# A change to a kernel

A Trainium2 kernel in raw Bass. Each change is traced through the code before it is run; then its result is given, and at the end why.

## The inputs

The reference program's inputs, by name, type and shape:

~~~text
x: float32 [16, 128, 256]
ctx_1024: float32 [16, 128, 256]
L0_attn_in_proj_w: float32 [5, 256, 640]
L0_attn_conv_w: float32 [5, 512, 4]
L0_attn_conv_b: float32 [5, 512]
L0_attn_out_proj_w: float32 [5, 512, 256]
L0_attn_ssm_ln_g: float32 [5, 256]
L0_attn_ssm_ln_b: float32 [5, 256]
L0_attn_wq: float32 [256, 1024]
L0_attn_wk: float32 [256, 1024]
L0_attn_wv: float32 [256, 1024]
L0_attn_wo: float32 [1024, 256]
L0_attn_attn_ln_g: float32 [256]
L0_attn_attn_ln_b: float32 [256]
L0_xattn_W_q: float32 [256, 256]
L0_xattn_b_q: float32 [256]
L0_xattn_W_k: float32 [256, 256]
L0_xattn_b_k: float32 [256]
L0_xattn_W_v: float32 [256, 256]
L0_xattn_b_v: float32 [256]
L0_xattn_W_o: float32 [256, 256]
L0_xattn_b_o: float32 [256]
L0_ffn_router_kernel_DE: float32 [256, 8]
L0_ffn_kernel_gating_EDF: float32 [8, 256, 512]
L0_ffn_kernel_up_EDF: float32 [8, 256, 512]
L0_ffn_kernel_down_EFD: float32 [8, 512, 256]
L1_attn_Wq: float32 [256, 256]
L1_attn_Wk: float32 [256, 256]
L1_attn_Wv: float32 [256, 256]
L1_xattn_inv_scale_factor: float32 [1, 1]
L1_xattn_ln1_w: float32 [256]
L1_xattn_ln1_b: float32 [256]
L1_xattn_ln2_w: float32 [256]
L1_xattn_ln2_b: float32 [256]
L1_xattn_ln3_w: float32 [256]
L1_xattn_ln3_b: float32 [256]
L1_xattn_ln4_w: float32 [256]
L1_xattn_ln4_b: float32 [256]
L1_ffn_rhs: float32 [256, 256]
~~~

## The kernel

This version passes the check below. Parts that the changes do not touch are left out, as marked.

~~~python
from contextlib import ExitStack
import concourse.bass as bass
from concourse import mybir
F32 = mybir.dt.float32
F32R = mybir.dt.float32r
BF16 = mybir.dt.bfloat16
I32 = mybir.dt.int32
U32 = mybir.dt.uint32
ALU = mybir.AluOpType
ACT = mybir.ActivationFunctionType
AX = mybir.AxisListType
P = 128
SEQS = 16
D = 256
KD = D // P
GS = 4
GROUPS = SEQS // GS
GT = GS * P
# ... lines 19 to 22 left out
TAPS = 4
SSM_LAYERS = 5
EPS = 1e-5
BANK = 512
# ... lines 27 to 31 left out
def stage_load_and_norm(nc, ctx, io, mem):
    X, ACTV, ACT_T, ident, neghalf = mem["x"], mem["act"], mem["act_t"], mem["ident"], mem["neghalf"]
    sem = lambda name: mem["sems"](name)
    x_loaded = [sem(f"n0_x_loaded{g}") for g in range(GROUPS)]
# ... lines 36 to 45 left out
    psum, stats, mv, ve = mem["psum"], mem["stats"], mem["mv"], mem["ve"]
    with nc.Block() as block:
# ... lines 48 to 54 left out
        def _(pool):
# ... lines 56 to 60 left out
            for t in (ident, mem["ident_bf"]):
                pool.affine_select(out=t[:, :], in_=t[:, :], compare_op=ALU.not_equal, fill=1.0, base=0,
                                   pattern=[[-1, P]], channel_multiplier=1).then_inc(consts_ready, 1)
# ... lines 64 to 102 left out
        def _(pe):
            pe.wait_ge(consts_ready, 4)
            for h in range(SEQS // 2):
# ... lines 106 to 108 left out
                for s in range(2):
                    for k in range(KD):
                        col = k * D + s * P
# ... lines 112 to 121 left out
def split_w_in(pool, mem, layer, in_use=None):
# ... lines 123 to 130 left out
def stage_ssm(nc, ctx, io, mem):
    ACTV, ACT_T, ident, neghalf, psum = mem["act"], mem["act_t"], mem["ident"], mem["neghalf"], mem["psum"]
# ... lines 133 to 135 left out
    sb = lambda name, shape: ctx.enter_context(nc.sbuf_tensor(name, shape, F32))
    sem = lambda name: mem["sems"]("s_" + name)
# ... lines 138 to 174 left out
    LAST = SSM_LAYERS - 1
# ... lines 176 to 180 left out
    with nc.Block() as block:
# ... lines 182 to 201 left out
        def _(pe):
# ... lines 203 to 269 left out
            def layer_steps(layer):
                first, last = layer_is(layer, 0), layer_is(layer, LAST)
# ... lines 272 to 281 left out
        def _(act):
            def front(layer, g, first=False):
# ... lines 284 to 291 left out
                for c in range(KI):
# ... lines 293 to 295 left out
                    nc.scalar.activation(conv[:, c, :], XS(c)[:, :], ACT.Identity, bias=conv_b[:, c:c + 1],
                                         scale=conv_w[:, c, TAPS - 1:TAPS]).then_inc(tap_last, 1)
# ... lines 298 to 319 left out
            def layer_steps(layer):
                first, last = layer_is(layer, 0), layer_is(layer, LAST)
# ... lines 322 to 340 left out
        def _(dve):
# ... lines 342 to 389 left out
            def layer_steps(layer):
                first, last = layer_is(layer, 0), layer_is(layer, LAST)
# ... lines 392 to 455 left out
def stage_self_attention(nc, ctx, io, mem):
    X, ACTV, ACT_T, ident, neghalf, psum = mem["x"], mem["act"], mem["act_t"], mem["ident"], mem["neghalf"], mem["psum"]
    sb = lambda name, shape, dt=F32: ctx.enter_context(nc.sbuf_tensor("a_" + name, shape, dt))
    sem = lambda name: mem["sems"]("a_" + name)
# ... lines 460 to 470 left out
    neg_max, total, inv = (sb(name, [P, 4, 4]) for name in ("neg_max", "total", "inv"))
# ... lines 472 to 498 left out
    Y = lambda U: psum[6 + U % 2][:, 0:D]
# ... lines 500 to 508 left out
    with nc.Block() as block:
        @block.tensor
        def _(pe):
# ... lines 512 to 531 left out
            for m in range(LAST_TICK + 1):
# ... lines 533 to 560 left out
                if 0 <= t < TICKS and t % 2 == 1:
                    G, octet, s, _ = place(t)
                    U = t // 2
# ... lines 564 to 590 left out
        def _(act):
# ... lines 592 to 600 left out
            for m in range(LAST_TICK + 1):
# ... lines 602 to 613 left out
                if unit:
                    U = unit[0]
# ... lines 616 to 623 left out
        def _(dve):
# ... lines 625 to 638 left out
            for m in range(LAST_TICK + 1):
# ... lines 640 to 652 left out
                if unit:
                    U = unit[0]
# ... lines 655 to 705 left out
EXPERTS = 8
# ... lines 707 to 712 left out
CHOICES = 2
SLOT_TILES = CHOICES * SEQS + EXPERTS - 1
def norm_state(nc, ctx, mem, name, width):
    norm = {"width": width, "neghalf": mem["neghalf"]}
    for what, shape in (("stats", [P, width, 6]), ("mv", [P, width, 2]), ("ve", [P, width])):
        norm[what] = ctx.enter_context(nc.sbuf_tensor(f"{name}_{what}", shape, F32))
# ... lines 719 to 741 left out
XHEAD = D // HEADS
HPC = P // XHEAD
ROWT = 32
TILES = P // ROWT
def stage_cross_attention(nc, ctx, io, mem):
    X, ident, neghalf, psum = mem["x"], mem["ident"], mem["neghalf"], mem["psum"]
    sb = lambda name, shape, dt=F32: ctx.enter_context(nc.sbuf_tensor("x_" + name, shape, dt))
    sem = lambda name: mem["sems"]("x_" + name)
# ... lines 750 to 768 left out
    neg_max, total, inv = (sb(name, [P, 2, TILES, 4]) for name in ("neg_max", "total", "inv"))
# ... lines 770 to 787 left out
    Y = lambda b: psum[6 + b % 2][:, D:2 * D]
# ... lines 789 to 799 left out
        G, i = divmod(m, GROUP_TICKS)
        return [(G + 1, JOB_TICKS.index(i))] if G < GROUPS - 1 and i in JOB_TICKS else []
    with nc.Block() as block:
# ... lines 803 to 828 left out
        def _(pool):
# ... lines 830 to 832 left out
            for r in range(TILES):
# ... lines 834 to 836 left out
                pool.affine_select(out=sel[rows, 0:1], in_=sel[rows, 0:1], compare_op=ALU.is_ge, fill=1.0,
                                   base=-XHEAD, pattern=[[1, 1]], channel_multiplier=1).then_inc(setup, 1)
                pool.wait_ge(setup, 2 * r + 1)
                pool.affine_select(out=sel[rows, 1:2], in_=sel[rows, 1:2], compare_op=ALU.is_ge, fill=1.0,
                                   base=XHEAD - 1, pattern=[[1, 1]], channel_multiplier=-1).then_inc(setup, 1)
# ... lines 842 to 895 left out
        def _(dve):
# ... lines 897 to 901 left out
            def job(G, j):
                kind, k = divmod(j, KD)
# ... lines 904 to 980 left out
        def _(act):
            def job(G, j):
                kind, k = divmod(j, KD)
# ... lines 984 to 987 left out
                elif kind == 3:
                    act.wait_ge(q_ready, n + 1)
                    act.activation(q_t[:, G % 2, k, :], JOB[k][:, :], ACT.Identity, bias=bq_scaled[:, k:k + 1],
                                   scale=XHEAD ** -0.5).then_inc(q_copied, 1)
# ... lines 992 to 1023 left out
        def _(pe):
            def job(G, j):
                kind, k = divmod(j, KD)
# ... lines 1027 to 1063 left out
            for m in range(LAST_TICK + 1):
# ... lines 1065 to 1090 left out
                if b is not None:
# ... lines 1092 to 1098 left out
                    for i in range(4):
                        c, par = divmod(i, 2)
                        for r in range(TILES):
                            rows = slice(r * ROWT, (r + 1) * ROWT)
# ... lines 1103 to 1107 left out
                if b is not None:
# ... lines 1109 to 1112 left out
                    for k in range(KD):
                        mm = product(pe, Y(b), [x[:, k, :] for x in o_t], [x[:, k, :] for x in wo], k == 0, k == KD - 1)
                    mm.then_inc(y_ready, 1)
                for G, j in jobs_at(m):
                    job(G, j)
def stage_experts(nc, ctx, io, mem):
# ... lines 1119 to 1126 stand in the diff
    z_t = sb("z_t", [P, KD, SEQS * P])
    table = lambda name: sb(name, [P, SEQS, EXPERTS])
# ... lines 1129 to 1151 stand in the diff
    rows_t = sb("rows_t", [P, 2, KD, P])
# ... lines 1153 to 1160 stand in the diff
    reached_ready, token_seq, token_lane = sem("reached_ready"), sem("token_seq"), sem("token_lane")
    hot_ready, sum_ready = sem("hot_ready"), sem("sum_ready")
    index_ready, weights_at_ready = sem("index_ready"), sem("weights_at_ready")
    gathered = [sem(f"gathered{i}") for i in range(3)]
    y_sent = [sem(f"y_sent{i}") for i in range(3)]
    zt_ready, zt_copied = sem("zt_ready"), sem("zt_copied")
    gate_ready, up_ready, silu_ready, h_ready = sem("gate_ready"), sem("up_ready"), sem("silu_ready"), sem("h_ready")
    ht_ready, ht_copied = sem("ht_ready"), sem("ht_copied")
    down_ready, y_copied = sem("down_ready"), sem("y_copied")
# ... lines 1170 to 1181 stand in the diff
            sp.dma_start(router[:, :], io["router_laid"]).then_inc(r_loaded, 16)
            for G in range(GROUPS):
                sp.wait_ge(z_act, 2 * G + 2)
# ... lines 1185 to 1200 stand in the diff
            pool.memset(earlier[:, :], 1.0).then_inc(made, 1)
            pool.memset(before_e[:, :, :], float(P)).then_inc(made, 1)
            pool.wait_ge(made, 1)
            pool.affine_select(out=earlier[:, :], in_=earlier[:, :], compare_op=ALU.is_ge, fill=0.0, base=-1,
                               pattern=[[1, P]], channel_multiplier=-1).then_inc(consts, 1)
            pool.wait_ge(made, 2)
            pool.affine_select(out=before_e[:, :, :], in_=before_e[:, :, :], compare_op=ALU.is_ge, fill=0.0, base=-1,
                               pattern=[[1, EXPERTS], [-1, EXPERTS]], channel_multiplier=0).then_inc(consts, 1)
            numbers(fills[:, :], [[P, SEQS]]).then_inc(consts, 1)
            numbers(lane[:, :], [[1, P]]).then_inc(consts, 1)
# ... lines 1211 to 1228 stand in the diff
                pe.wait_ge(z_act, 2 * G + 2)
                pe.wait_ge(z_dve, 2 * G + 2)
                if G == GROUPS - 1:
# ... lines 1232 to 1238 left out
            for G in range(GROUPS):
                pe.wait_ge(tr_act, G + 1)
                pe.wait_ge(tr_dve, G + 1)
                for b in range(G * GS, (G + 1) * GS):
                    for k in range(KD):
                        mm = pe.matmul(LOGIT[:, b, :], z_t[:, k, b * P:(b + 1) * P], router[:, k * EXPERTS:(k + 1) * EXPERTS],
                                       start=(k == 0), stop=(k == KD - 1))
            mm.then_inc(logit_ready, 1)
            pe.wait_ge(consts, CONSTS)
# ... lines 1248 to 1255 left out
            pe.wait_ge(token_seq, 1)
            pe.wait_ge(token_lane, 1)
            for n in range(CHOICES * SEQS):
                pe.wait_ge(hot_ready, n // HOTS_AT_ONCE + 1)
# ... lines 1260 to 1316 left out
        def _(act):
            for e in range(EXPERTS_EARLY + 2, EXPERTS):
                mem["load_expert"](act, e)
            act.wait_ge(shift_ready, 1)
            for G in range(GROUPS):
                for b in range(G * GS, (G + 1) * GS, 2):
                    act.activation(z[:, b, :], X[:, b, :], ACT.Identity, bias=shift[:, b:b + 1],
                                   scale=mem["ve"][:, b:b + 1]).then_inc(z_act, 1)
            for G in range(GROUPS):
                act.wait_ge(tr_ready, G * KD + 1)
                act.activation(z_t[:, 0, G * GT:(G + 1) * GT], TR(G, 0)[:, :], ACT.Copy).then_inc(tr_act, 1)
            act.wait_ge(route_exp, 1)
            act.activation(prob[:, :, :], logit[:, :, :], ACT.Exp).then_inc(route_done, 1)
            act.wait_ge(consts, CONSTS)
            act.wait_ge(reached_ready, 1)
            act.activation(token[:, :, 1, :], reached[:, :, :], ACT.Copy, scale=lane_no[:, 0:1]).then_inc(token_lane, 1)
            act.wait_ge(route_exp, 2)
            act.activation(col["e"][:, :], col["gap"][:, :], ACT.Exp).then_inc(route_done, 1)
            def copy_rows(t):
# ... lines 1336 to 1338 left out
                act.activation(rows_t[:, t % 2, :, :], ZT.rearrange("p (k t) -> p k t", k=KD), ACT.Copy).then_inc(zt_copied, 1)
# ... lines 1340 to 1342 left out
                    act.wait_ge(h_ready, t - 1)
                act.activation(gate[:, t % 2, :], GATE[t % 2][:, :], ACT.Silu).then_inc(silu_ready, 1)
            def copy_y(t):
# ... lines 1346 to 1352 stand in the diff
                    silu(t)
                if t + 1 < SLOT_TILES:
                    copy_rows(t + 1)
# ... lines 1356 to 1358 left out
        def _(dve):
            count = [0]
            def then(op):
                count[0] += 1
                op.then_inc(route_step, 1)
                dve.wait_ge(route_step, count[0])
            wide = lambda name: col[name][:, :].unsqueeze(2).broadcast_to([P, SEQS, EXPERTS])
            def normalise(G):
                for b in range(G * GS + 1, (G + 1) * GS, 2):
                    dve.tensor_scalar(z[:, b, :], X[:, b, :], mem["mv"][:, b, 0:1], mem["ve"][:, b:b + 1],
                                      ALU.subtract, ALU.mult).then_inc(z_dve, 1)
            def copy_turned(G):
                dve.wait_ge(tr_ready, G * KD + 2)
                dve.tensor_copy(z_t[:, 1, G * GT:(G + 1) * GT], TR(G, 1)[:, :]).then_inc(tr_dve, 1)
# ... lines 1373 to 1380 left out
            dve.scalar_tensor_tensor(out=shift[:, :], in0=mem["mv"][:, :, 0], scalar=-1.0, in1=mem["ve"][:, :],
                                     op0=ALU.mult, op1=ALU.mult).then_inc(shift_ready, 1)
# ... lines 1383 to 1391 left out
            dve.wait_ge(consts, CONSTS)
            then(dve.tensor_reduce(col["max"][:, :], LOGIT, AX.X, ALU.max))
            dve.tensor_tensor(logit[:, :, :], LOGIT, wide("max"), ALU.subtract).then_inc(route_exp, 1)
            dve.wait_ge(route_done, 1)
            then(dve.tensor_reduce(col["sum"][:, :], prob[:, :, :], AX.X, ALU.add))
            then(dve.reciprocal(col["inv"][:, :], col["sum"][:, :]))
            then(dve.tensor_tensor(prob[:, :, :], prob[:, :, :], wide("inv"), ALU.mult))
            largest(prob, "p1", "at1", first_hot)
            then(dve.scalar_tensor_tensor(out=left[:, :, :], in0=first_hot, scalar=-4.0, in1=prob[:, :, :],
                                          op0=ALU.mult, op1=ALU.add))
            largest(left, "p2", "at2", second_hot)
            dve.tensor_tensor(either[:, 0:SEQS, :], first_hot, second_hot, ALU.add).then_inc(either_ready, 1)
            dve.wait_ge(rank_ready, 1)
            held = RANK[:, SEQS * EXPERTS:].unsqueeze(2).broadcast_to([P, EXPERTS, SEQS])
            then(dve.tensor_tensor(over[:, :, :], held, fills[:, :].unsqueeze(1).broadcast_to([P, EXPERTS, SEQS]), ALU.is_gt))
            then(dve.tensor_reduce(tiles[:, :], over[:, :, :], AX.X, ALU.add))
            then(dve.tensor_tensor(carried[:, :, :], before_e[:, :, :],
                                   tiles[:, :].unsqueeze(1).broadcast_to([P, EXPERTS, EXPERTS]), ALU.mult))
            then(dve.tensor_reduce(base[:, :], carried[:, :, :], AX.X, ALU.add))
            then(dve.tensor_tensor(spot[:, :, :], RANK[:, 0:SEQS * EXPERTS].rearrange("p (b e) -> p b e", b=SEQS),
                                   base[:, :].unsqueeze(1).broadcast_to([P, SEQS, EXPERTS]), ALU.add))
# ... lines 1413 to 1443 stand in the diff
                    dve.wait_ge(down_ready, t - 1)
                dve.tensor_copy(h_t[:, t % 2, :, :], HT[t % 2][:, :].rearrange("p (f t) -> p f t", f=KF)).then_inc(ht_copied, 1)
            def fuse(t):
# ... lines 1447 to 1450 left out
                dve.tensor_tensor(h[:, t % 2, :], gate[:, t % 2, :], UP[t % 2][:, :], ALU.mult).then_inc(h_ready, 1)
            for t in range(SLOT_TILES + 1):
                if t >= 1:
                    copy_h(t - 1)
                if t < SLOT_TILES:
# ... lines 1456 to 1458 left out
def stage_second_layer(nc, ctx, io, mem, out):
    X, ident, ident_bf, psum = mem["x"], mem["ident"], mem["ident_bf"], mem["psum"]
    sb = lambda name, shape, dt=F32: ctx.enter_context(nc.sbuf_tensor("l_" + name, shape, dt))
    sem = lambda name: mem["sems"]("l_" + name)
    pair = lambda name, shape: (sb(name + "_hi", shape, F32R), sb(name + "_lo", shape, F32R))
    norm_a, norm_c, norm_x, norm_q, norm_o, norm_f = (norm_state(nc, ctx, mem, "l" + n, GS) for n in "acxqof")
    for name, norm in (("a", norm_a), ("c", norm_c), ("q", norm_q)):
        norm["shift"], norm["neg_mean"] = sb("shift_" + name, [P, GS]), sb("neg_mean_" + name, [P, GS])
        norm["shift_ready"], norm["neg_mean_ready"] = sem("shift_ready_" + name), sem("neg_mean_ready_" + name)
# ... lines 1468 to 1477 left out
    neg_max, total, inv = sb("neg_max", [P, GS]), sb("total", [P, GS]), sb("inv", [P, GS])
# ... lines 1479 to 1507 left out
    wide = lambda i: rows[:, i, :].unsqueeze(1).broadcast_to([P, GS, D])
# ... lines 1509 to 1511 left out
    amax, scale, inv_scale = (sb(n, [P, 2, GS]) for n in ("amax", "scale", "inv_scale"))
# ... lines 1513 to 1521 left out
    wtr_ready, wt_ready, scales_ready, col_scale_ready = (sem(n) for n in (
        "wtr_ready", "wt_ready", "scales_ready", "col_scale_ready"))
    q_step, rounded, quantised = sem("q_step"), sem("rounded"), sem("quantised")
# ... lines 1525 to 1533 stand in the diff
    CT = CO = psum[4:6]
    CS, CPT = psum[6], psum[7]
    FT, FY = psum[6], psum[6:8]
# ... lines 1537 to 1547 left out
    x_rows = lambda G: lambda i: X[:, G * GS + i, :]
    c_rows = lambda G: lambda i: context[:, G % 2, i, :]
    def invert_and_shift(pool, norm, G):
        pool.wait_ge(norm["var_ready"], G + 1)
        pool.tensor_tensor(norm["neg_mean"][:, :], norm["mv"][:, :, 0], neg_one[:, :], ALU.mult).then_inc(norm["neg_mean_ready"], 1)
# ... lines 1553 to 1555 left out
        pool.tensor_tensor(norm["shift"][:, :], norm["neg_mean"][:, :], norm["ve"][:, :], ALU.mult).then_inc(norm["shift_ready"], 1)
    def apply_on_act(act, norm, G, rows, outs):
        act.wait_ge(norm["shift_ready"], G + 1)
        for i in range(GS):
            act.activation(outs(i), rows(i), ACT.Identity, bias=norm["shift"][:, i:i + 1],
                           scale=norm["ve"][:, i:i + 1]).then_inc(norm["z_ready"], 1)
# ... lines 1562 to 1569 stand in the diff
            load_context(0)
            sp.dma_start(gains[:, :, :], io["qk_gains_laid"]).then_inc(p_loaded, 16)
            sp.dma_start(factor[:, :], io["L1_xattn_inv_scale_factor"].broadcast_to([P, 1])).then_inc(p_loaded, 16)
# ... lines 1573 to 1578 stand in the diff
            for h in range(2 * GROUPS):
                sp.wait_ge(fx_ready, h + 1)
                sp.dma_start(out[2 * h:2 * h + 2].rearrange("b t d -> t b d"), X[:, 2 * h:2 * h + 2, :]).then_inc(stored, 16)
# ... lines 1582 to 1607 stand in the diff
                            pool.tensor_tensor(w[LO][:, i, :], w_raw[:, i, :], w[HI][:, i, :].bitcast(F32),
                                               ALU.subtract).then_inc(w_split, 1)
                elif phase == MEASURE_C:
                    invert_and_shift(pool, norm_c, G)
                elif phase == ADD:
# ... lines 1613 to 1615 left out
                    pool.tensor_tensor(vg[:, :, :], cn[:, :, :], wide(0), ALU.mult).then_inc(vg_ready, 1)
# ... lines 1617 to 1619 left out
                    pool.tensor_tensor(cv[:, G % 2, :, :], vg[:, :, :], wide(1), ALU.add).then_inc(cv_ready, 1)
# ... lines 1621 to 1624 left out
                elif phase == CPROBS:
                    pool.wait_ge(norm_x["z_ready"], G * GS + GS)
                    group = X[:, G * GS:(G + 1) * GS, :]
                    pool.tensor_tensor(group, group, wide(3), ALU.add).then_inc(xb_ready, 1)
# ... lines 1629 to 1632 left out
                elif phase == STORE:
                    for h in range(2):
                        b = G * GS + 2 * h
                        pool.wait_ge(fy_scaled, b + 2)
                        pool.tensor_tensor(X[:, b:b + 2, :], X[:, b:b + 2, :], product_out[:, G % 2, 2 * h:2 * h + 2, :],
                                           ALU.add).then_inc(fx_ready, 1)
# ... lines 1639 to 1760 left out
        def _(act):
# ... lines 1762 to 1769 left out
            for step, phase, G in schedule():
# ... lines 1771 to 1802 left out
                elif phase == PROBS:
# ... lines 1804 to 1807 left out
                    for k in range(KD):
                        act.wait_ge(ktr_ready, G * KD + k + 1)
                        act.activation(ck_t[:, G % 2, k, :], CT[k][:, :], ACT.Identity, bias=gains[:, 3, k:k + 1],
                                       scale=gains[:, 2, k:k + 1]).then_inc(ck_ready, 1)
                elif phase == TURN_Q:
# ... lines 1813 to 1815 left out
                    for k in range(KD):
                        act.wait_ge(qtr_ready, G * KD + k + 1)
                        act.activation(cq_t[:, k, :], CT[k][:, :], ACT.Identity, bias=scaled[:, 1, k:k + 1],
                                       scale=scaled[:, 0, k:k + 1]).then_inc(cq_ready, 1)
# ... lines 1820 to 1822 left out
                elif phase == CPROBS:
                    act.wait_ge(cpt_ready, G + 1)
                    act.activation(cprob_t[:, :, :], CPT[:, :].rearrange("p (s k) -> p s k", s=GS), ACT.Copy).then_inc(cpt_copied, 1)
                elif phase == COUT:
# ... lines 1827 to 1830 left out
                    for s in range(GS):
                        act.activation(o[:, s, :], CO[s // 2][:, (s % 2) * D:(s % 2 + 1) * D], ACT.Copy,
                                       scale=cinv[:, s:s + 1]).then_inc(co_scaled, 1)
                elif phase == MULTIPLY:
                    act.wait_ge(ftr_ready, G + 1)
                    act.activation(xq_t[:, :, :], FT[:, :].bitcast(BF16).rearrange("p (i t) -> p i t", t=P),
                                   ACT.Copy).then_inc(ftr_copied, 1)
        @block.vector
        def _(dve):
            def maxima(bank, to, ready):
                dve.tensor_reduce(to[:, :], bank[:, :].rearrange("p (s k) -> p s k", s=GS), AX.X, ALU.max,
                                  negate=True).then_inc(ready, 1)
            count = [0]
            def then(op):
                count[0] += 1
                op.then_inc(w_step, 1)
                dve.wait_ge(w_step, count[0])
            def setup():
                dve.wait_ge(wf_loaded, 16)
                then(dve.tensor_reduce(w_amax[:, :], wf[:, :, :], AX.X, ALU.max, apply_absolute_value=True))
                then(dve.tensor_scalar(w_scale[:, :], w_amax[:, :], 1e-12, 1.0 / INT8_MAX, ALU.max, ALU.mult))
                then(dve.reciprocal(w_inv[:, :], w_scale[:, :]))
                for c in range(KD):
                    then(dve.tensor_scalar(wt1[:, c, :], wf[:, c, :], w_inv[:, c:c + 1], MAGIC, ALU.mult, ALU.add))
                then(dve.tensor_scalar(wt2[:, :, :], wt1[:, :, :], -MAGIC, INT8_MAX, ALU.add, ALU.min))
                then(dve.tensor_scalar(wfq[:, :, :], wt2[:, :, :], -INT8_MAX, None, ALU.max))
                for c in range(KD):
                    then(dve.tensor_scalar(diag[:, c, :], ident[:, :], w_scale[:, c:c + 1], None, ALU.mult))
                dve.wait_ge(p_loaded, 96)
# ... lines 1860 to 1882 stand in the diff
                        dve.wait_ge(xh_ready, G * KD + k + 1)
                        dve.tensor_tensor(xg[LO][:, k, :], TR[k][:, :], xg[HI][:, k, :].bitcast(F32),
                                          ALU.subtract).then_inc(xl_ready, 1)
# ... lines 1886 to 1891 left out
                elif phase == PROBS:
                    dve.wait_ge(exp_ready, G + 1)
                    dve.reciprocal(inv[:, :], total[:, :]).then_inc(inv_ready, 1)
                elif phase == ADD:
                    dve.wait_ge(inv_ready, G + 1)
                    dve.wait_ge(o_ready, G + 1)
                    for s in range(GS):
                        b = G * GS + s
                        dve.scalar_tensor_tensor(out=X[:, b, :], in0=O[s // 2][:, (s % 2) * D:(s % 2 + 1) * D],
                                                 scalar=inv[:, s:s + 1], in1=X[:, b, :], op0=ALU.mult,
                                                 op1=ALU.add).then_inc(added, 1)
# ... lines 1903 to 1912 left out
                elif phase == CPROBS:
                    dve.wait_ge(cexp_ready, G + 1)
                    dve.reciprocal(cinv[:, :], ctotal[:, :]).then_inc(cinv_ready, 1)
# ... lines 1916 to 1918 left out
                elif phase == CADD:
# ... lines 1920 to 1925 left out
                    for i in range(GS):
                        x_row = X[:, G * GS + i, :]
# ... lines 1928 to 1932 left out
                elif phase == SCALE_F:
                    norm_apply(dve, norm_f, G, x_rows(G), lambda i: zf[:, i, :])
                    dve.wait_ge(norm_f["z_ready"], G * GS + GS)
                    base = G * (3 + GS)
# ... lines 1937 to 1940 left out
                    dve.reciprocal(inv_scale[:, par, :], scale[:, par, :]).then_inc(q_step, 1)
                elif phase == QUANTISE:
                    base = G * (3 + GS)
                    dve.wait_ge(q_step, base + 3)
                    for i in range(GS):
                        dve.tensor_scalar(t1[:, i, :], zf[:, i, :], inv_scale[:, par, i:i + 1], MAGIC, ALU.mult, ALU.add).then_inc(q_step, 1)
                    dve.wait_ge(q_step, base + 3 + GS)
                    dve.tensor_scalar(t2[:, :, :], t1[:, :, :], -MAGIC, INT8_MAX, ALU.add, ALU.min).then_inc(rounded, 1)
# ... lines 1949 to 1952 left out
                elif phase == STORE:
# ... lines 1954 to 1956 left out
                    for s in range(GS):
                        dve.scalar_tensor_tensor(out=product_out[:, par, s, :], in0=FY[s // 2][:, (s % 2) * D:(s % 2 + 1) * D],
                                                 scalar=scale[:, par, s:s + 1], in1=col_scale[:, :], op0=ALU.mult,
                                                 op1=ALU.mult).then_inc(fy_scaled, 1)
# ... lines 1961 to 1966 left out
def decoder(nc, io, out):
    ctx = ExitStack()
    with ctx:
        sb = lambda name, shape, dt=F32: ctx.enter_context(nc.sbuf_tensor(name, shape, dt))
        sem = lambda name: ctx.enter_context(nc.semaphore(name))
        mem = {"psum": [ctx.enter_context(nc.psum_tensor(f"bank{i}", [P, BANK], F32)) for i in range(8)]}
# ... lines 1973 to 1975 left out
        mem["ident_bf"] = sb("ident_bf", [P, P], BF16)
        mem["causal"] = sb("causal", [P, P], BF16)
        mem["neghalf"] = sb("neghalf", [P, SEQS])
# ... lines 1979 to 1989 stand in the diff
        mem["act_t"] = (asb("act_t_hi", [P, KD, SEQS * P], F32R), asb("act_t_lo", [P, KD, SEQS * P], F32R))
        mem["attn_w"] = (asb("attn_w_hi", [P, 4, KD * WIDE], F32R), asb("attn_w_lo", [P, 4, KD * WIDE], F32R))
        mem["attn_g"], mem["attn_b"] = asb("attn_g", [P, D]), asb("attn_b", [P, D])
# ... lines 1993 to 1998 left out
        with ExitStack() as ssm_ctx:
# ... lines 2000 to 2024 left out
            def load_ln(sp, layer):
                for tile, name in ((ln_g, "L0_attn_ssm_ln_g"), (ln_b, "L0_attn_ssm_ln_b")):
                    sp.dma_start(tile[:, :], io[name][bass.ds(layer, 1), :].broadcast_to([P, D])).then_inc(
# ... lines 2028 to 2053 left out
        mem["expert_raw"] = esb("expert_raw", [P, EXPERTS * EXPERT_COLS])
# ... lines 2055 to 2103 left out
~~~

## The check

Each version is built for the chip and then run in the instruction-level simulator with its race detector on. The run must end, and the outputs must be finite and agree with the reference within bounds. A version can fail by a data race, a semaphore race, a deadlock, NaN or inf, wrong values, a read of memory that it has not written, or a refusal by the build. The simulator fills memory that was never written with NaN and refuses most reads of bytes that still belong to an earlier tile.

## Change 1, to the kernel above

~~~diff
--- before.py
+++ after.py
@@ -1119,8 +1119,8 @@
     X, ident, psum = mem["x"], mem["ident"], mem["psum"]
     sb = lambda name, shape, dt=F32: ctx.enter_context(nc.sbuf_tensor("e_" + name, shape, dt))
     sem = lambda name: mem["sems"]("e_" + name)
-    W, slot_of, weight = mem["expert_raw"], mem["slot_of"], mem["share"]
-    z_rows, y_rows = mem["z_rows"], mem["y_rows"]
+    W = mem["expert_raw"]
+    z_rows, x_rows, share_rows = mem["z_rows"], mem["x_rows"], mem["share_rows"]
     router = sb("router", [P, KD * EXPERTS])
     shift = sb("shift", [P, SEQS])
     z = sb("z", [P, SEQS, D])
@@ -1129,23 +1129,27 @@
     logit, prob, left, cand, iota, spot = (table(x) for x in ("logit", "prob", "left", "cand", "iota", "spot"))
     hots, picked = (sb(x, [P, CHOICES, SEQS, EXPERTS]) for x in ("hots", "picked"))
     first_hot, second_hot = hots[:, 0, :, :], hots[:, 1, :, :]
-    col = {name: sb(name, [P, SEQS]) for name in ("max", "sum", "inv", "p1", "p2", "at1", "at2", "e", "gap")}
+    col = {name: sb(name, [P, SEQS]) for name in ("max", "sum", "inv", "p1", "p2", "at1", "at2", "e", "gap", "w1", "w2")}
+    share = sb("share", [P, SEQS, EXPERTS])
+    nought = sb("nought", [P, D])
     either = sb("either", [P, SEQS + 1, EXPERTS], BF16)
     earlier, ones_bf = sb("earlier", [P, P], BF16), sb("ones_bf", [P, P], BF16)
     before_e = sb("before_e", [P, EXPERTS, EXPERTS])
     fills = sb("fills", [P, SEQS])
     over, tiles = sb("over", [P, EXPERTS, SEQS]), sb("tiles", [P, EXPERTS])
     carried, base = sb("carried", [P, EXPERTS, EXPERTS]), sb("base", [P, EXPERTS])
-    pos, in_tile = sb("pos", [P, CHOICES * SEQS]), sb("in_tile", [P, CHOICES * SEQS], U32)
-    lane, lane_no = sb("lane", [P, P]), sb("lane_no", [P, 1])
+    pos, pos_int = sb("pos", [P, CHOICES * SEQS]), sb("pos_int", [P, CHOICES * SEQS], U32)
+    lane_int, in_tile = sb("lane_int", [P, CHOICES * SEQS], U32), sb("in_tile", [P, CHOICES * SEQS])
+    lane, lane_no, spare = sb("lane", [P, P], BF16), sb("lane_no", [P, 1]), sb("spare", [P, 1])
     tile_start = sb("tile_start", [P, SLOT_TILES + 1])
     seq_no = sb("seq_no", [P, CHOICES * SEQS])
     lane_hot = sb("lane_hot", [P, CHOICES * SEQS, P], BF16)
-    reached = sb("reached", [P, CHOICES * SEQS, SLOT_TILES + 1], BF16)
-    token = sb("token", [P, CHOICES * SEQS, 2, SLOT_TILES + 1], BF16)
-    summed = sb("summed", [P, 2, SLOT_TILES + 1])
-    numbered = sb("numbered", [P, SLOT_TILES + 1])
+    token = sb("token", [P, CHOICES * SEQS, 3, SLOT_TILES + 1], BF16)
+    reached = token[:, :, 2, :]
+    summed = sb("summed", [P, 3, SLOT_TILES + 1])
+    numbered, spared = sb("numbered", [P, SLOT_TILES + 1]), sb("spared", [P, SLOT_TILES + 1])
     index = sb("index", [P, SLOT_TILES], U32)
+    share_at = sb("share_at", [P, SLOT_TILES], U32)
     passed, expert_of = sb("passed", [P, SLOT_TILES, EXPERTS - 1]), sb("expert_of", [P, SLOT_TILES])
     weights_at = sb("weights_at", [P, SLOT_TILES], I32)
     rows = sb("rows", [P, 3, D])
@@ -1153,8 +1157,11 @@
     gate, h = sb("gate", [P, 2, FFN]), sb("h", [P, 2, FFN])
     h_t = sb("h_t", [P, 2, KF, P])
     y = sb("y", [P, 3, D])
+    weight = sb("weight", [P, SLOT_TILES])
     r_loaded, consts, made = sem("r_loaded"), sem("consts"), sem("made")
-    shift_ready, z_act, z_dve, z_stored = sem("shift_ready"), sem("z_act"), sem("z_dve"), sem("z_stored")
+    shift_ready, z_act, z_dve = sem("shift_ready"), sem("z_act"), sem("z_dve")
+    nought_ready, z_stored, x_stored = sem("nought_ready"), sem("z_stored"), sem("x_stored")
+    share_ready, share_stored, share_at_ready, weighed = sem("share_ready"), sem("share_stored"), sem("share_at_ready"), [sem(f"weighed{i}") for i in range(3)]
     tr_ready, tr_act, tr_dve = sem("tr_ready"), sem("tr_act"), sem("tr_dve")
     logit_ready, route_step, route_exp, route_done = sem("logit_ready"), sem("route_step"), sem("route_exp"), sem("route_done")
     either_ready, rank_ready, in_tile_ready = sem("either_ready"), sem("rank_ready"), sem("in_tile_ready")
@@ -1170,12 +1177,12 @@
     TR = lambda G, k: psum[(2 * G + k) % 6]
     LOGIT = psum[6][:, 0:SEQS * EXPERTS].rearrange("p (b e) -> p b e", b=SEQS)
     RANK = psum[7][:, 0:(SEQS + 1) * EXPERTS]
-    SUM = psum[6][:, BANK // 2:BANK // 2 + 2 * (SLOT_TILES + 1)]
+    SUM = psum[6][:, BANK // 2:BANK // 2 + 3 * (SLOT_TILES + 1)]
     ZT = psum[0][:, 0:D]
     GATE, UP, HT = psum[1:3], psum[3:5], psum[5:7]
     Y = psum[7][:, 0:D]
     HOTS_AT_ONCE = 8
-    CONSTS = 10
+    CONSTS = 11
     with nc.Block() as block:
         @block.sync
         def _(sp):
@@ -1185,16 +1192,22 @@
                 sp.wait_ge(z_dve, 2 * G + 2)
                 sp.dma_start(z_rows[G * GT:(G + 1) * GT].rearrange("(b t) d -> t b d", t=P),
                              z[:, G * GS:(G + 1) * GS, :]).then_inc(z_stored, 16)
-            for t in range(SLOT_TILES):
-                sp.wait_ge(y_copied, t + 1)
-                sp.dma_start(y_rows[t * P:(t + 1) * P], y[:, t % 3, :]).then_inc(y_sent[t % 3], 16)
-            for i in range(3):
-                sp.wait_ge(y_sent[i], 16 * (SLOT_TILES // 3))
-            sp.sem_inc(mem["y_stored"], 1)
+            sp.wait_ge(nought_ready, 1)
+            sp.dma_start(z_rows[SEQS * P:SEQS * P + P], nought[:, :]).then_inc(z_stored, 16)
+            sp.dma_start(share_rows[SEQS * P * EXPERTS:].rearrange("(p e) a -> p (e a)", e=EXPERTS),
+                         nought[:, 0:EXPERTS]).then_inc(share_stored, 16)
+            for G in range(GROUPS):
+                sp.dma_start(x_rows[G * GT:(G + 1) * GT].rearrange("(b t) d -> t b d", t=P),
+                             X[:, G * GS:(G + 1) * GS, :]).then_inc(x_stored, 16)
+            sp.dma_start(x_rows[SEQS * P:SEQS * P + P], nought[:, :]).then_inc(x_stored, 16)
+            sp.wait_ge(share_ready, 1)
+            sp.dma_start(share_rows[0:SEQS * P * EXPERTS].rearrange("(b t e) a -> t b (e a)", t=P, e=EXPERTS),
+                         share[:, :, :]).then_inc(share_stored, 16)
         @block.gpsimd
         def _(pool):
-            numbers = lambda out, pattern, by_lane=0: pool.iota(
-                out, pattern=pattern, base=0, channel_multiplier=by_lane, allow_small_or_imprecise_dtypes=True)
+            numbers = lambda out, pattern, by_lane=0, base=0: pool.iota(
+                out, pattern=pattern, base=base, channel_multiplier=by_lane, allow_small_or_imprecise_dtypes=True)
+            pool.memset(nought[:, :], 0.0).then_inc(nought_ready, 1)
             numbers(iota[:, :, :], [[0, SEQS], [1, EXPERTS]]).then_inc(consts, 1)
             pool.memset(either[:, SEQS, :], 0.0).then_inc(consts, 1)
             pool.memset(ones_bf[:, :], 1.0).then_inc(consts, 1)
@@ -1211,18 +1224,38 @@
             numbers(tile_start[:, :], [[P, SLOT_TILES + 1]]).then_inc(consts, 1)
             numbers(seq_no[:, :], [[0, CHOICES], [1, SEQS]]).then_inc(consts, 1)
             numbers(lane_no[:, :], [[0, 1]], 1).then_inc(consts, 1)
-            pool.wait_ge(consts, CONSTS)
-            N, T = CHOICES * SEQS, SLOT_TILES + 1
-            pool.wait_ge(reached_ready, 1)
-            pool.tensor_tensor(token[:, :, 0, :], reached[:, :, :], seq_no[:, :].unsqueeze(2).broadcast_to([P, N, T]),
-                               ALU.mult).then_inc(token_seq, 1)
-            pool.wait_ge(z_stored, 16 * GROUPS)
-            pool.wait_ge(index_ready, 1)
-            for t in range(SLOT_TILES):
+            numbers(spare[:, :], [[0, 1]], 1, SEQS * P).then_inc(consts, 1)
+            def fetch_rows(t):
                 if t >= 3:
                     pool.wait_ge(zt_ready, t - 2)
                 pool.indirect_dma_start(out=rows[:, t % 3, :], out_offset=None, in_=z_rows,
                                         in_offset=bass.IndirectOffsetOnAxis(ap=index[:, t:t + 1], axis=0)).then_inc(gathered[t % 3], 16)
+            def fetch_weight(t):
+                if t == 0:
+                    pool.wait_ge(share_at_ready, 1)
+                    pool.wait_ge(share_stored, 32)
+                pool.indirect_dma_start(out=weight[:, t:t + 1], out_offset=None, in_=share_rows,
+                                        in_offset=bass.IndirectOffsetOnAxis(ap=share_at[:, t:t + 1], axis=0)).then_inc(weighed[t % 3], 16)
+            def add_rows(t):
+                pool.wait_ge(y_copied, t + 1)
+                if t >= 1:
+                    pool.wait_ge(y_sent[(t - 1) % 3], 16 * ((t - 1) // 3) + 16)
+                else:
+                    pool.wait_ge(x_stored, 16 * (GROUPS + 1))
+                pool.indirect_dma_start(out=x_rows, out_offset=bass.IndirectOffsetOnAxis(ap=index[:, t:t + 1], axis=0),
+                                        in_=y[:, t % 3, :], in_offset=None, compute_op=ALU.add).then_inc(y_sent[t % 3], 16)
+            pool.wait_ge(z_stored, 16 * (GROUPS + 1))
+            pool.wait_ge(index_ready, 1)
+            for t in range(SLOT_TILES + 3):
+                if t < SLOT_TILES:
+                    fetch_rows(t)
+                if 2 <= t < SLOT_TILES + 2:
+                    fetch_weight(t - 2)
+                if t >= 3:
+                    add_rows(t - 3)
+            last = SLOT_TILES - 1
+            pool.wait_ge(y_sent[last % 3], 16 * (last // 3) + 16)
+            pool.sem_inc(mem["x_complete"], 1)
         @block.tensor
         def _(pe):
             for G in range(GROUPS):
@@ -1346,7 +1379,8 @@
                 act.wait_ge(down_ready, t + 1)
                 if t >= 3:
                     act.wait_ge(y_sent[t % 3], 16 * (t // 3))
-                act.activation(y[:, t % 3, :], Y, ACT.Copy).then_inc(y_copied, 1)
+                act.wait_ge(weighed[t % 3], 16 * (t // 3) + 16)
+                act.activation(y[:, t % 3, :], Y, ACT.Copy, scale=weight[:, t:t + 1]).then_inc(y_copied, 1)
             copy_rows(0)
             for t in range(SLOT_TILES + 1):
                 if t < SLOT_TILES:
@@ -1413,31 +1447,44 @@
             then(dve.tensor_tensor(picked[:, :, :, :], hots[:, :, :, :],
                                    spot[:, :, :].unsqueeze(1).broadcast_to([P, CHOICES, SEQS, EXPERTS]), ALU.mult))
             then(dve.tensor_reduce(pos[:, :], picked[:, :, :, :].rearrange("p c b e -> p (c b) e"), AX.X, ALU.add))
-            then(dve.tensor_copy(slot_of[:, :], pos[:, :]))
-            dve.tensor_scalar(in_tile[:, :], slot_of[:, :], P - 1, None, ALU.bitwise_and).then_inc(in_tile_ready, 1)
+            then(dve.tensor_copy(pos_int[:, :], pos[:, :]))
+            then(dve.tensor_scalar(lane_int[:, :], pos_int[:, :], P - 1, None, ALU.bitwise_and))
+            dve.tensor_copy(in_tile[:, :], lane_int[:, :]).then_inc(in_tile_ready, 1)
             N, T = CHOICES * SEQS, SLOT_TILES + 1
-            dve.tensor_tensor(reached[:, :, :], pos[:, :].unsqueeze(2).broadcast_to([P, N, T]),
+            dve.tensor_tensor(reached, pos[:, :].unsqueeze(2).broadcast_to([P, N, T]),
                               tile_start[:, :].unsqueeze(1).broadcast_to([P, N, T]), ALU.is_ge).then_inc(reached_ready, 1)
+            dve.wait_ge(reached_ready, 1)
+            dve.tensor_tensor(token[:, :, 0, :], reached, seq_no[:, :].unsqueeze(2).broadcast_to([P, N, T]),
+                              ALU.mult).then_inc(token_seq, 1)
             dve.wait_ge(in_tile_ready, 1)
-            for at in range(0, N, HOTS_AT_ONCE):
-                some = slice(at, at + HOTS_AT_ONCE)
-                dve.tensor_tensor(lane_hot[:, some, :], lane[:, :].unsqueeze(1).broadcast_to([P, HOTS_AT_ONCE, P]),
-                                  in_tile[:, some].unsqueeze(2).broadcast_to([P, HOTS_AT_ONCE, P]), ALU.is_equal).then_inc(hot_ready, 1)
+            for n in range(N):
+                hot = dve.tensor_scalar(lane_hot[:, n, :], lane[:, :], in_tile[:, n:n + 1], None, ALU.is_equal)
+                if n % HOTS_AT_ONCE == HOTS_AT_ONCE - 1:
+                    hot.then_inc(hot_ready, 1)
             later = EXPERTS - 1
             then(dve.tensor_tensor(passed[:, :, :], tile_start[:, 0:SLOT_TILES].unsqueeze(2).broadcast_to([P, SLOT_TILES, later]),
                                    base[:, 1:].unsqueeze(1).broadcast_to([P, SLOT_TILES, later]), ALU.is_ge))
             then(dve.tensor_reduce(expert_of[:, :], passed[:, :, :], AX.X, ALU.add))
             dve.tensor_scalar(weights_at[:, :], expert_of[:, :], float(EXPERT_COLS), None, ALU.mult).then_inc(weights_at_ready, 1)
             dve.wait_ge(sum_ready, 1)
-            then(dve.tensor_copy(summed[:, :, :], SUM.rearrange("p (a t) -> p a t", a=2)))
+            then(dve.tensor_copy(summed[:, :, :], SUM.rearrange("p (a t) -> p a t", a=3)))
             then(dve.scalar_tensor_tensor(out=numbered[:, :], in0=summed[:, 0, :], scalar=float(P), in1=summed[:, 1, :],
                                           op0=ALU.mult, op1=ALU.add))
-            dve.tensor_tensor(index[:, :], numbered[:, 0:SLOT_TILES], numbered[:, 1:], ALU.subtract).then_inc(index_ready, 1)
+            then(dve.scalar_tensor_tensor(out=spared[:, :], in0=summed[:, 2, :], scalar=spare[:, 0:1], in1=numbered[:, :],
+                                          op0=ALU.mult, op1=ALU.subtract))
+            dve.scalar_tensor_tensor(out=index[:, :], in0=spared[:, 1:], scalar=spare[:, 0:1], in1=spared[:, 0:SLOT_TILES],
+                                     op0=ALU.add, op1=ALU.subtract).then_inc(index_ready, 1)
+            dve.wait_ge(index_ready, 1)
+            dve.scalar_tensor_tensor(out=share_at[:, :], in0=index[:, :], scalar=float(EXPERTS), in1=expert_of[:, :],
+                                     op0=ALU.mult, op1=ALU.add).then_inc(share_at_ready, 1)
             dve.tensor_tensor(col["gap"][:, :], col["p2"][:, :], col["p1"][:, :], ALU.subtract).then_inc(route_exp, 1)
             dve.wait_ge(route_done, 2)
             then(dve.tensor_scalar(col["sum"][:, :], col["e"][:, :], 1.0, None, ALU.add))
-            then(dve.reciprocal(weight[:, 0:SEQS], col["sum"][:, :]))
-            then(dve.tensor_tensor(weight[:, SEQS:], col["e"][:, :], weight[:, 0:SEQS], ALU.mult))
+            then(dve.reciprocal(col["w1"][:, :], col["sum"][:, :]))
+            then(dve.tensor_tensor(col["w2"][:, :], col["e"][:, :], col["w1"][:, :], ALU.mult))
+            then(dve.tensor_tensor(first_hot, first_hot, wide("w1"), ALU.mult))
+            then(dve.tensor_tensor(second_hot, second_hot, wide("w2"), ALU.mult))
+            dve.tensor_tensor(share[:, :, :], first_hot, second_hot, ALU.add).then_inc(share_ready, 1)
             def copy_h(t):
                 dve.wait_ge(ht_ready, t + 1)
                 if t >= 2:
@@ -1525,9 +1572,7 @@
     ftr_ready, ftr_copied, fy_ready, fy_scaled, fx_ready = (sem(n) for n in (
         "ftr_ready", "ftr_copied", "fy_ready", "fy_scaled", "fx_ready"))
     stored = sem("stored")
-    mine = sb("mine", [P, 2, CHOICES, GS, D])
-    mine_loaded = [sem(f"mine_loaded{i}") for i in range(2)]
-    combined = sem("combined")
+    x_loaded = [sem(f"x_loaded{G}") for G in range(GROUPS)]
     TR = K = psum[0:2]
     S, PT = psum[0], psum[1]
     Q = V = O = psum[2:4]
@@ -1562,8 +1607,13 @@
     with nc.Block() as block:
         @block.sync
         def _(sp):
+            load_rows = lambda G: sp.dma_start(X[:, G * GS:(G + 1) * GS, :], mem["x_rows"][G * GT:(G + 1) * GT].rearrange(
+                "(b t) d -> t b d", t=P)).then_inc(x_loaded[G], 16)
+            sp.wait_ge(mem["x_complete"], 1)
+            load_rows(0)
             for i, name in enumerate(("Wq", "Wk", "Wv")):
                 sp.dma_start(w_raw[:, i, :], io["L1_attn_" + name + "_laid"]).then_inc(w_loaded[i], 16)
+            load_rows(1)
             load_context = lambda G: sp.dma_start(context[:, G % 2, :, :], io["ctx_1024"][G * GS:(G + 1) * GS].rearrange(
                 "b t d -> t b d")).then_inc(c_loaded[G % 2], 16)
             sp.dma_start(wf[:, :, :], io["rhs_laid"]).then_inc(wf_loaded, 16)
@@ -1573,6 +1623,8 @@
             for i, name in enumerate(("ln3_w", "ln3_b", "ln4_w", "ln4_b")):
                 sp.dma_start(rows[:, i, :], io["L1_xattn_" + name].unsqueeze(0).broadcast_to([P, D])).then_inc(p_loaded, 16)
             load_context(1)
+            load_rows(2)
+            load_rows(3)
             for G in range(2, GROUPS):
                 sp.wait_ge(norm_c["z_ready"], (G - 1) * GS)
                 load_context(G)
@@ -1582,26 +1634,12 @@
             sp.wait_ge(stored, 16 * 2 * GROUPS)
         @block.gpsimd
         def _(pool):
-            def gather(G):
-                if G >= 2:
-                    pool.wait_ge(combined, (G - 1) * CHOICES * GS)
-                for c in range(CHOICES):
-                    for i in range(GS):
-                        at = c * SEQS + G * GS + i
-                        pool.indirect_dma_start(out=mine[:, G % 2, c, i, :], out_offset=None, in_=mem["y_rows"],
-                                                in_offset=bass.IndirectOffsetOnAxis(ap=mem["slot_of"][:, at:at + 1], axis=0)
-                                                ).then_inc(mine_loaded[G % 2], 16)
-            pool.wait_ge(mem["y_stored"], 1)
-            gather(0)
             pool.memset(neg_one[:, :], -1.0).then_inc(neg_one_ready, 1)
             pool.wait_ge(neg_one_ready, 1)
-            gather(1)
             pool.memset(ones[:, :], 1.0).then_inc(ones_ready, 1)
             for step, phase, G in schedule():
                 if phase == MEASURE:
                     invert_and_shift(pool, norm_a, G)
-                    if G + 2 < GROUPS:
-                        gather(G + 2)
                     if G == 0:
                         for i in range(3):
                             pool.wait_ge(w_hi, i + 1)
@@ -1860,23 +1898,12 @@
                 dve.reciprocal(inv_factor[:, :], factor[:, :]).then_inc(inv_factor_ready, 1)
                 dve.wait_ge(inv_factor_ready, 1)
                 dve.tensor_scalar(scaled[:, :, :], gains[:, 0:2, :], inv_factor[:, 0:1], None, ALU.mult).then_inc(scaled_ready, 1)
-            def combine(G):
-                dve.wait_ge(mine_loaded[G % 2], (G // 2 + 1) * CHOICES * GS * 16)
-                for c in range(CHOICES):
-                    for i in range(GS):
-                        x_row = X[:, G * GS + i, :]
-                        if c > 0:
-                            dve.wait_ge(combined, (G * CHOICES + c - 1) * GS + i + 1)
-                        at = c * SEQS + G * GS + i
-                        dve.scalar_tensor_tensor(out=x_row, in0=mine[:, G % 2, c, i, :], scalar=mem["share"][:, at:at + 1],
-                                                 in1=x_row, op0=ALU.mult, op1=ALU.add).then_inc(combined, 1)
-                dve.wait_ge(combined, (G + 1) * CHOICES * GS)
             for step, phase, G in schedule():
                 par = G % 2
                 if step == SETUP and G == 0:
                     setup()
                 if phase == MEASURE:
-                    combine(G)
+                    dve.wait_ge(x_loaded[G], 16)
                     norm_measure(dve, norm_a, G, x_rows(G))
                 elif phase == PROJECT:
                     for k in range(KD):
@@ -1979,11 +2006,11 @@
         mem["stats"] = sb("stats", [P, SEQS, 6])
         mem["mv"] = sb("mv", [P, SEQS, 2])
         mem["ve"] = sb("ve", [P, SEQS])
-        mem["slot_of"] = sb("slot_of", [P, CHOICES * SEQS], U32)
-        mem["share"] = sb("share", [P, CHOICES * SEQS])
-        mem["z_rows"] = nc.dram_tensor("z_rows", (SEQS * P, D), F32, kind="Internal").ap()
-        mem["y_rows"] = nc.dram_tensor("y_rows", (SLOT_TILES * P, D), F32, kind="Internal").ap()
-        mem["y_stored"] = sem("y_stored")
+        spare_rows = (SEQS + 1) * P
+        mem["z_rows"] = nc.dram_tensor("z_rows", (spare_rows, D), F32, kind="Internal").ap()
+        mem["x_rows"] = nc.dram_tensor("x_rows", (spare_rows, D), F32, kind="Internal").ap()
+        mem["share_rows"] = nc.dram_tensor("share_rows", (spare_rows * EXPERTS, 1), F32, kind="Internal").ap()
+        mem["x_complete"] = sem("x_complete")
         attn_ctx = ExitStack()
         asb = lambda name, shape, dt=F32: attn_ctx.enter_context(nc.sbuf_tensor(name, shape, dt))
         mem["act"] = asb("act", [P, SEQS, D])
~~~

### Trace

1. The diff in order.
 - Experts, names: `weight` and `share` become local; `x_rows` and `share_rows` replace `y_rows`.
 - Experts, buffers: new `nought`, `spare`, `spared`, `share_at`, `w1`, `w2`; `reached` becomes plane 2 of `token`.
 - `SUM` grows to 3 planes; `CONSTS` goes from 10 to 11.
 - SP: zero rows, X stores and share stores replace the y stores.
 - Pool: loop of `fetch_rows`, `fetch_weight`, `add_rows`.
 - Act: `copy_y` scales by `weight`.
 - DVE: new index, share and one-hot arithmetic.
 - Second layer: `mine`, `gather`, `combine` go; `load_rows` and `x_loaded` arrive.
 - `decoder`: three DRAM tensors of new sizes and `x_complete`.

2. Constants. Increments of `consts`: iota, either, ones_bf, earlier, before_e, fills, lane, tile_start, seq_no, lane_no, spare make 11, equal to `CONSTS`. `nought` has its own `nought_ready`. `numbers(spare, [[0, 1]], 1, SEQS * P)` gives 2048 + p. `lane` in BF16 holds 0..127 exactly.

3. PSUM bank 6. SLOT_TILES = 39, so T = 40 and SUM spans columns 256 to 376, clear of LOGIT at 0 to 128 and inside 512. The matmul that fills SUM is in left-out lines; its operand's planes cannot be read, but its printed waits are `token_seq`, `token_lane` and `hot_ready`.

4. Is plane 2 of `token` written before PE reads it? DVE writes `reached` with `reached_ready`, waits for it, then writes plane 0 with `token_seq`. PE waits `token_seq`, so plane 2 is done. Act writes plane 1 after `reached_ready` and `consts`. The planes are disjoint bytes. `seq_no` is covered by DVE's earlier `dve.wait_ge(consts, CONSTS)`.

5. One-hots: 32 `tensor_scalar` instructions, with an increment at n = 7, 15, 23, 31. Does the increment cover the seven before it? The Trainium skill (PSUM, engine and sequencer instructions) states that the VectorE queue is strict FIFO, and the increment is attached to the eighth instruction, so it finishes behind the others. PE's wait `n // 8 + 1` matches 4 increments. The scalar `in_tile` is now F32, copied from `lane_int`, and guarded by `in_tile_ready`.

6. Index arithmetic. With c the count and m the number, `spared` = c·spare − m. `index[t]` = spared[t+1] + spare − spared[t]. Occupied slot: the difference in c is 1, so index = token number. Empty slot: 2048 + p. At t = 38, c[39] is 0, since positions stay below 4992. Magnitudes stay below 40·2175 = 87000, exact in FP32. `index_ready` is waited before `share_at` = 8·index + expert, whose maximum is 2175·8 + 7 = 17407, below 17408. `expert_of` passed through `then`.

7. Share values. `first_hot` and `second_hot` are scaled in place only after `picked` and `either` used them on the same DVE, with `then` between. `share` is laid in DRAM at (b·128 + t)·8 + e, the same formula as `share_at`. Spare entries get 1024 zeros from `nought[:, 0:EXPERTS]`.

8. SP counts. `z_stored`: 4 + 1 DMAs = 80, Pool waits 80. `x_stored`: 4 + 1 = 80, waited in `add_rows(0)`. `share_stored`: 32, waited in `fetch_weight(0)`. Each wait asks the full total, so several DMAs sharing a semaphore do not confuse it. `share_ready` depends on DVE and Act work before the tile loop, not on Pool's gathers, so no cycle starts there.

9. Semaphore `weighed[t % 3]`: can `fetch_weight(k + 3)` fill the count Act wants for k? It is issued in iteration k + 5. Iteration k + 4 ran `add_rows(k + 1)`, which waited `y_copied` ≥ k + 2, hence `copy_y(k)` had already met its wait. First trip: k = 0 wait 16; k = 3 wait 32. Last: k = 38 wait 208, 13 fetches. Ordered.

10. Semaphore `y_sent`. `add_rows(t)` waits for add t − 1 in full: t = 1 waits y_sent[0] ≥ 16; t = 20 waits y_sent[1] ≥ 112 (adds 1, 4 … 19 are 7). Adds into `x_rows` are therefore serial, which the accumulate warning of the Trainium skill (DMA) demands. Act's `copy_y(t)` waits 16·(t // 3), add t − 3, before rewriting `y[t % 3]`; add t comes after that copy. Final wait: y_sent[2] ≥ 208, then `x_complete`.

11. Repeated destination in one DMA? One tile belongs to one expert, and a token's two choices are different experts, so token rows in a tile are unique; empty slots take 2048 + p, distinct per lane. Accumulation is issued from Pool, which is the software path that supports it.

12. Deadlock. Pool iteration t + 1 fetches rows t + 1 after `add_rows(t − 3)`, which needs `copy_y(t − 3)`, behind tile t − 3's down product. Act at step t takes `copy_rows(t + 1)`, so it needs only a copy three tiles or more back. `copy_y(t − 1)` needs `fetch_weight(t − 1)`, in iteration t + 1 before its own add. At t = 0..2 there are no adds. Tail: t = 39 and 40 fetch weights 37 and 38, t = 41 adds 38. PE's order and the position of `copy_y` are in left-out lines; the printed dependences form no cycle.

13. Second layer. SP waits `x_complete` before `load_rows(0)`; loads 1, 2, 3 follow later on that queue. Each has its own semaphore, and DVE waits `x_loaded[G]` ≥ 16 before `norm_measure`. Does anything touch X[G] sooner? `ADD`, `CPROBS` and `STORE` follow MEASURE for that G. The loads use the layout of the stores. Writing X cannot overtake the X stores, since `x_stored` preceded the adds. The waits lost with `combine` and `gather` guarded `mine`, `y_rows` and the adds into X: `mine`, `y_rows` and those adds are gone, and `norm_measure`'s reads of X[G] now wait for `x_loaded[G]`.

14. Space. Expert-stage growth is about 2 KiB per partition (`nought` 1024, `share` 512, small tables), partly offset by a smaller `lane`; the total cannot be formed. `mine` frees 16 KiB later.

15. The riskiest access is the accumulate into `x_rows` over rows that the previous tile touched; `pool.wait_ge(y_sent[(t - 1) % 3], ...)` closes it. No fault was found, so a pass is forecast; left-out PE lines and space are the remaining doubt.

Verdict before the run: it passes the check (chance of passing: 83 in 100).

### Result

The version passed the check. It also gave the right result on a Trainium2 chip.

## Why change 1 passed

A near version failed with a semaphore race:

~~~text
SemaphoreRace: Activation (I-13587) waits for semaphore $243 e_weighed >= 16, which can be met by Pool (I-9877) (incremented it to 16) and also by Pool (I-9884) (incremented it to 32): on hardware the wait may pass after either.
~~~

From that version to this one:

~~~diff
--- before.py
+++ after.py
@@ -1162,5 +1162,5 @@
     shift_ready, z_act, z_dve = sem("shift_ready"), sem("z_act"), sem("z_dve")
     nought_ready, z_stored, x_stored = sem("nought_ready"), sem("z_stored"), sem("x_stored")
-    share_ready, share_stored, share_at_ready, weighed = sem("share_ready"), sem("share_stored"), sem("share_at_ready"), sem("weighed")
+    share_ready, share_stored, share_at_ready, weighed = sem("share_ready"), sem("share_stored"), sem("share_at_ready"), [sem(f"weighed{i}") for i in range(3)]
     tr_ready, tr_act, tr_dve = sem("tr_ready"), sem("tr_act"), sem("tr_dve")
     logit_ready, route_step, route_exp, route_done = sem("logit_ready"), sem("route_step"), sem("route_exp"), sem("route_done")
@@ -1236,5 +1236,5 @@
                     pool.wait_ge(share_stored, 32)
                 pool.indirect_dma_start(out=weight[:, t:t + 1], out_offset=None, in_=share_rows,
-                                        in_offset=bass.IndirectOffsetOnAxis(ap=share_at[:, t:t + 1], axis=0)).then_inc(weighed, 16)
+                                        in_offset=bass.IndirectOffsetOnAxis(ap=share_at[:, t:t + 1], axis=0)).then_inc(weighed[t % 3], 16)
             def add_rows(t):
                 pool.wait_ge(y_copied, t + 1)
@@ -1380,5 +1380,5 @@
                 if t >= 3:
                     act.wait_ge(y_sent[t % 3], 16 * (t // 3))
-                act.wait_ge(weighed, 16 * SLOT_TILES if t >= SLOT_TILES - 2 else 16 * (t + 1))
+                act.wait_ge(weighed[t % 3], 16 * (t // 3) + 16)
                 act.activation(y[:, t % 3, :], Y, ACT.Copy, scale=weight[:, t:t + 1]).then_inc(y_copied, 1)
             copy_rows(0)
~~~

The easiest place to break was the count that tells Act a tile's `weight` column has landed. Pool issues `fetch_weight(t)` in iteration t + 2 and `add_rows(t)`, with its `y_copied` wait, in iteration t + 3, after that iteration's fetch.

In the near version every fetch did `.then_inc(weighed, 16)`, and Act's first copy waited `weighed` >= 16. Fetch 1 is issued in iteration 3, ahead of `add_rows(0)`, so nothing made it follow that wait, and nothing made it follow fetch 0's increment either. The message names this shape: Activation waits for 16, and Pool increments to 16 and to 32 can both meet it. The message gives the instructions by ids and counts, not by names; only `fetch_weight` increments `weighed`, 16 at a time, so the increments to 16 and to 32 are fetches 0 and 1.

Here `weighed[t % 3]` gives fetches 0, 1 and 2 separate semaphores. The next user of a semaphore, fetch k + 3, is issued in iteration k + 5, after `add_rows(k + 1)` in iteration k + 4 waited `y_copied` >= k + 2. Copy k had by then met `16 * (k // 3) + 16`.

The rule, that among increments of equal size one which a wait did not count must be ordered after the wait or after the increments it counted, fits the message. The Trainium skill's DMA page agrees: two in-flight DMAs on one semaphore can fill each other's count, so it advises one semaphore per in-flight slot. The passing version also ran right on the chip; the near version's chip behaviour is not run.

The trace in hindsight. The forecast was right. Step 9 decided it: it asked whether fetch k + 3 could fill the count meant for k and closed it through `add_rows(k + 1)`, with last value 208 for 13 fetches, which recounts correctly.

Step 15 ranked the accumulate into `x_rows` as riskiest, whereas the near version broke on `weighed`; both were closed.

Steps 3 and 12 rested partly on left-out PE lines and the unseen position of `copy_y`; step 13 took the phase order from a `schedule()` that is not printed. The pass settles, for the simulator, those doubts and the space total left open in step 14; the correct chip run adds that the result held there.

To carry over. When a change adds per-tile DMAs that signal another engine, find how many can be issued before the consumer's wait for the oldest is known to have passed or the oldest is known to have landed, and check that those use different semaphores or that the wait asks the full total of those sharing one.
